# Moving the first batch's duplicate-token count to the scalar engine with sign sums, and rescheduling the idle-row, lead and slot steps across the engines

A Trainium2 kernel in raw Bass, reviewed for correctness before it was run.

## The reference

~~~python
import numpy as np
import jax
import jax.numpy as jnp
def _softmax(x, axis=-1):
    return jax.nn.softmax(x, axis=axis)
def _gelu(x):
    return jax.nn.gelu(x, approximate=True)
def _silu(x):
    return jax.nn.silu(x)
def _sigmoid(x):
    return jax.nn.sigmoid(x)
def _layernorm(x, axis=-1, eps=1e-05):
    m = jnp.mean(x, axis=axis, keepdims=True)
    v = jnp.var(x, axis=axis, keepdims=True)
    return (x - m) / jnp.sqrt(v + eps)
def _scatter_add(tgt, idx, src, axis=0):
    return tgt.at[idx].add(src)
def _segment_sum(src, seg, n):
    return jax.ops.segment_sum(src, seg, n)
kernel_name = 'mk_adaln_ffn_d1_seqx_r2_032373'
def setup_inputs(seed: int=0):
    np.random.seed(seed)
    _w = jnp.asarray
    def _rec_inputs():
        import jax
        import jax.numpy as jnp
        _rk = jax.random.key(seed)
        x = -0.000125 + 0.9999 * jax.random.normal(jax.random.fold_in(_rk, 1), (2, 2048, 512), jnp.float32)
        _lenS = 2048 - jax.random.randint(jax.random.fold_in(_rk, 7), (2,), 0, max(1, 2048 // 4) + 1, jnp.int32)
        _lenS2 = 2048 - jax.random.randint(jax.random.fold_in(_rk, 8), (2,), 0, max(1, 2048 // 4) + 1, jnp.int32)
        cond_1024 = jax.random.uniform(jax.random.fold_in(_rk, 11), (2, 512), jnp.float32, 0.0, 0.999927)
        return (x, cond_1024)
    x, cond_1024 = _rec_inputs()
    def _L0_cond_setup():
        import jax, jax.numpy as jnp
        import numpy as np
        DT = 0.001
        key = jax.random.key(seed)
        k1, k2 = jax.random.split(key)
        inputs = jax.random.normal(k1, (16, 1024, 512), dtype=jnp.float32)
        initial_state = jax.random.uniform(k2, (16, 512), dtype=jnp.float32)
        return {'inputs': inputs, 'initial_state': initial_state}
    _L0_cond_all = _L0_cond_setup()
    _L0_cond_in = {k: v for k, v in _L0_cond_all.items() if k in ()}
    del _L0_cond_all
    def _L0_ffn_setup():
        import jax, jax.numpy as jnp
        import numpy as np
        B, S, D = (4, 1024, 512)
        N_EXPERTS, EXPERT_SIZE = (16, 128)
        WIDTH = N_EXPERTS * EXPERT_SIZE
        key = jax.random.key(seed)
        k_x, k_w1, k_w2, k_g = jax.random.split(key, 4)
        x = jax.random.normal(k_x, (B, S, D), dtype=jnp.float32)
        w1 = jax.random.normal(k_w1, (D, WIDTH), dtype=jnp.float32) / np.sqrt(D).astype(np.float32)
        b1 = jnp.zeros((WIDTH,), dtype=jnp.float32)
        w2 = jax.random.normal(k_w2, (WIDTH, D), dtype=jnp.float32) / np.sqrt(WIDTH).astype(np.float32)
        b2 = jnp.zeros((D,), dtype=jnp.float32)
        return {'x': x, 'w1': w1, 'b1': b1, 'w2': w2, 'b2': b2}
    _L0_ffn_all = _L0_ffn_setup()
    _L0_ffn_in = {k: v for k, v in _L0_ffn_all.items() if k in ('w1', 'b1', 'w2', 'b2')}
    del _L0_ffn_all
    return {'x': x, 'cond_1024': cond_1024, 'L0_ffn_w1': _L0_ffn_in['w1'], 'L0_ffn_b1': _L0_ffn_in['b1'], 'L0_ffn_w2': _L0_ffn_in['w2'], 'L0_ffn_b2': _L0_ffn_in['b2']}
def reference(x, cond_1024, L0_ffn_w1, L0_ffn_b1, L0_ffn_w2, L0_ffn_b2):
    import jax
    import jax.numpy as jnp
    def _L0_cond_ref(inputs, initial_state):
        import jax, jax.numpy as jnp
        import numpy as np
        DT = 0.001
        rates = jax.nn.relu(inputs) * DT
        c = initial_state[:, None, :] + jnp.cumsum(rates, axis=1)
        fl = jnp.floor(c)
        prev = jnp.concatenate([jnp.floor(initial_state)[:, None, :], fl[:, :-1, :]], axis=1)
        spikes = fl - prev
        return spikes / DT
    def _L0_ffn_ref(x, w1, b1, w2, b2):
        import jax, jax.numpy as jnp
        import numpy as np
        B, S, D = (4, 1024, 512)
        N_EXPERTS, EXPERT_SIZE = (16, 128)
        WIDTH = N_EXPERTS * EXPERT_SIZE
        h = jax.nn.relu(jnp.einsum('bsd,dw->bsw', x, w1) + b1)
        return jnp.einsum('bsw,wd->bsd', h, w2) + b2
    x = x + _L0_ffn_ref(_L0_cond_ref(x, cond_1024), L0_ffn_w1, L0_ffn_b1, L0_ffn_w2, L0_ffn_b2)
    return x
_drawn_inputs = setup_inputs
def setup_inputs(seed=0):
    import zlib
    import numpy as np
    out = dict(_drawn_inputs(seed))
    spreads = {'L0_ffn_b1': (0.0, 0.8), 'L0_ffn_b2': (0.0, 0.8)}
    factors = {}
    for name, (base, spread) in spreads.items():
        noise = np.random.default_rng([zlib.crc32(name.encode()), seed]).standard_normal(out[name].shape)
        drawn = base * np.exp(spread * noise) if base else spread * noise
        out[name] = jnp.asarray(drawn.astype(out[name].dtype))
    for name, factor in factors.items():
        out[name] = (out[name] * factor).astype(out[name].dtype)
    return out
~~~

## The kernel before

This version passed the check below.

Parts that the change does not touch are left out, as marked.

~~~python
from contextlib import ExitStack
import numpy as np
import concourse.bass as bass
from concourse import mybir
ALU = mybir.AluOpType
ACT = mybir.ActivationFunctionType
AXIS = mybir.AxisListType
F32 = mybir.dt.float32
BF16 = mybir.dt.bfloat16
I32 = mybir.dt.int32
P = 128
DT = 0.001
PER_DT = float(np.float32(1.0 / float(np.float32(DT))))
def spike_ffn(nc, x, x_turned, cond, cond_cols, w1, w_pairs, b1_cols, b2, out):
    B, S, D = x.shape
    F = w1.shape[1]
    BLK = S // P
    DC = D // P
    FC = F // P
    NE = B * DC
    ROWS = B * S
    XQ = 4
    TQ = BLK // XQ
    XH = 8
    TH = BLK // XH
    WQ = 4
    STRIP = 32
    STRIPS = P // STRIP
    BY_HAND = 9
    WARM = 8
    FAR = 4.0 * ROWS
    NOT_FIRST = 1024.0
    assert BLK == 16 and D == 512 and B == 2 and F == 2048
    x_blk = x.rearrange("b (p t) d -> b p t d", t=BLK)
    out_blk = out.rearrange("b (p t) d -> b p t d", t=BLK)
    out_rows = out.rearrange("b s d -> (b s) d")
    x_rows = x.rearrange("b s d -> (b s) d")
    x_sixteen = x_turned.rearrange("b d (k t) -> (b d k) t", t=BLK)
    def piece(q):
        return slice(q * TQ, (q + 1) * TQ)
    with ExitStack() as ctx:
        def sb(name, shape, dt=F32):
            return ctx.enter_context(nc.sbuf_tensor(name, shape, dt))
        def sem(name):
            return ctx.enter_context(nc.semaphore(name))
        def psum(name):
            return ctx.enter_context(nc.psum_tensor(name, [P, 512], F32))
        x_sb = [sb(f"x_sb{b}", [P, BLK, D]) for b in range(B)]
        w_sb = sb("w_sb", [P, FC, 2, D])
        w1_sb = sb("w1_sb", [P, DC, F])
        total_two = [sb(f"total_two{b}", [P, TH, D]) for b in range(B)]
        total = [sb(f"total{b}", [P, D]) for b in range(B)]
        block_sum = sb("block_sum", [P, B, DC, P + 1])
        under = [sb(f"under{b}", [P, DC, P]) for b in range(B)]
        idle_part = sb("idle_part", [P, D])
        idle_base = sb("idle_base", [P, D])
        idle_row = sb("idle_row", [P, D])
        b2_row = sb("b2_row", [P, D])
        weigh = sb("weigh", [P, 7 * P], BF16)
        same = sb("same", [P, D], BF16)
        hot = sb("hot", [P, NE, P])
        spk_t = sb("spk_t", [P, DC, P])
        ident = sb("ident", [P, P])
        upper = sb("upper", [P, P])
        up_to = sb("up_to", [P, P])
        ones = sb("ones", [P, P])
        token_keep = sb("token_keep", [P, DC * BLK], BF16)
        b1_col = sb("b1_col", [P, FC])
        relu_b1 = sb("relu_b1", [P, FC])
        minus_relu_b1 = sb("minus_relu_b1", [P, FC])
        start_c = sb("start_c", [P, NE])
        goal = sb("goal", [P, 2, NE])
        half_ulp = sb("half_ulp", [P, 2, NE])
# ... lines 74 to 79 left out
        theta_sum = sb("theta_sum", [P, 2, NE])
        part_i = sb("part_i", [P, 1], I32)
        strip_i = sb("strip_i", [P, 1], I32)
        strip_first = sb("strip_first", [P, 1])
# ... lines 84 to 171 left out
        totals_ready = sem("totals_ready")
        totals_summed = sem("totals_summed")
        blocks_compared = sem("blocks_compared")
        sums_ready = sem("sums_ready")
        idle_part_cleared = sem("idle_part_cleared")
        b2_first_in = sem("b2_first_in")
        idle_part_ready = sem("idle_part_ready")
        sixteen_listed = sem("sixteen_listed")
        sixteen_got = [sem(f"sixteen_got{b}") for b in range(B)]
        token_ready = sem("token_ready")
        token_spread = sem("token_spread")
        met_counted = sem("met_counted")
        leads_ready = sem("leads_ready")
        leads_before = sem("leads_before")
        slot_ready = sem("slot_ready")
        hot_ready = sem("hot_ready")
        slots_found = sem("slots_found")
        singles_listed = sem("singles_listed")
        general_listed = sem("general_listed")
        general_got = sem("general_got")
        odd_ready = sem("odd_ready")
        checks_summed = sem("checks_summed")
        redo_ready = sem("redo_ready")
        strip_first_ready = sem("strip_first_ready")
        strips_summed = sem("strips_summed")
        strips_copied = sem("strips_copied")
        idle_summed = sem("idle_summed")
# ... lines 199 to 225 left out
        def along(ap, m):
            return ap.rearrange("p (o k) -> p o k", o=1).to_broadcast([P, m, ap.shape[1]])
        def own(b):
            return slice(b * DC, (b + 1) * DC)
        def redo_count(eng):
# ... lines 231 to 233 left out
        def _(sp):
# ... lines 235 to 260 left out
            for m in range(11, FC):
                load_pair(m)
            sp.dma_start(b2_row[:, :], b2.rearrange("(o d) -> o d", o=1).to_broadcast([P, D])).then_inc(b2_in, 16)
            for i in range(WQ):
                part = slice(i * (F // WQ), (i + 1) * (F // WQ))
# ... lines 266 to 276 left out
        def _(pool):
            steps = [0]
            def chain(ins):
                steps[0] += 1
                ins.then_inc(pool_step, 1)
                pool.wait_ge(pool_step, steps[0])
            chain(pool.memset(ones[:, :], 1.0))
            pool.sem_inc(ones_ready, 1)
            chain(pool.memset(ident[:, :], 0.0))
            chain(pool.memset(weigh[:, :], NOT_FIRST))
            pool.iota(part_i[:, :], pattern=[[1, 1]], base=0, channel_multiplier=1).then_inc(const_ready, 1)
            pool.iota(slot_i[:, :], pattern=[[1, P]], base=1, channel_multiplier=0).then_inc(const_ready, 1)
            pool.iota(sixteen_i[:, :], pattern=[[P * P, NE]], base=0, channel_multiplier=P).then_inc(const_ready, 1)
            pool.affine_select(out=up_to[:, :], in_=ones[:, :], compare_op=ALU.is_ge, fill=0.0, base=0,
                               pattern=[[1, P]], channel_multiplier=-1).then_inc(const_ready, 1)
            pool.wait_ge(first_columns_ready, 1)
            pool.affine_select(out=ident[:, :], in_=ident[:, :], compare_op=ALU.not_equal, fill=1.0, base=0,
                               pattern=[[-1, P]], channel_multiplier=1).then_inc(const_ready, 1)
            pool.affine_select(out=upper[:, :], in_=ones[:, :], compare_op=ALU.is_gt, fill=0.0, base=0,
                               pattern=[[1, P]], channel_multiplier=-1).then_inc(const_ready, 1)
            pool.affine_select(out=weigh[:, :], in_=weigh[:, :], compare_op=ALU.is_gt, fill=1.0, base=3 * P,
                               pattern=[[-1, 7 * P]], channel_multiplier=1).then_inc(const_ready, 1)
            last_row = pool.to_reg(ROWS - 1)
            for b in range(B):
                pool.wait_ge(sixteen_listed, b + 1)
                for c in range(DC):
                    col = b * DC + c
                    pool.indirect_dma_start(out=rates[:, col, :], out_offset=None, in_=x_sixteen,
                                            in_offset=bass.IndirectOffsetOnAxis(ap=sixteen_at[:, col:col + 1], axis=0)
                                            ).then_inc(sixteen_got[b], 16)
            def add_row(to, row):
# ... lines 308 to 310 left out
            def add_idle(b, begin, end):
                for t in range(begin, end):
                    last = pool.tensor_tensor(x_sb[b][:, t, :], x_sb[b][:, t, :], idle_row[:, :], ALU.add)
                    if t % TQ == TQ - 1:
                        last.then_inc(idle_added[b][t // TQ], 1)
            pool.wait_ge(idle_copied, 1)
            pool.wait_ge(reading_psum, 1)
# ... lines 318 to 341 left out
            with pool.If(redo > 1):
                pool.wait_ge(singles_scattered, 16 * NE)
                pool.wait_ge(general_scattered, 16)
                pool.dma_start(own_init, cond.rearrange("(o b) d -> o b d", o=1).to_broadcast([P, B, D])).then_inc(
                    again_init_in, 16)
                for b in range(B):
                    with pool.Fori(1, redo) as tile:
# ... lines 349 to 355 left out
                        pool.indirect_dma_start(out=out_rows,
                                                out_offset=bass.IndirectOffsetOnAxis(ap=own_at_i[:, :], axis=0),
                                                in_=own_row, in_offset=None, bounds_check=last_row,
                                                oob_is_err=False).then_inc(again_scattered, 16)
                        pool.wait_ge(again_scattered, tile * 16 + b * BLK * 16)
                        pool.sem_inc(passed, 1)
# ... lines 362 to 364 left out
        def _(act):
            steps = [0]
            def chain(ins):
                steps[0] += 1
                ins.then_inc(act_step, 1)
                act.wait_ge(act_step, steps[0])
            act.dma_start(b1_col[:, :], b1_cols).then_inc(b1_in, 16)
            def table_chunk(m, part):
                act.wait_ge(w_in[m], 16)
                weights = table_hidden[:, m, part]
                chain(act.activation(weights, weights, ACT.Relu, bias=b1_col[:, m:m + 1], scale=PER_DT))
                act.activation(weights, weights, ACT.Identity, bias=minus_relu_b1[:, m:m + 1]).then_inc(table_hidden_ready, 1)
            def copy_sums(b):
                act.wait_ge(blocks_compared, b + 1)
                act.activation(block_sum[:, b, :, 1:P + 1], ps_turn[:, :].rearrange("p (c k) -> p c k", c=DC),
                               ACT.Copy).then_inc(sums_ready, 1)
            act.wait_ge(idle_part_cleared, 1)
            act.dma_start(idle_part[0:1, :], b2.rearrange("(o d) -> o d", o=1)).then_inc(b2_first_in, 16)
            act.wait_ge(b1_in, 16)
            act.activation(relu_b1[:, :], b1_col[:, :], ACT.Relu).then_inc(relu_b1_ready, 1)
            act.wait_ge(b1_ready, 1)
            for c in range(1, DC):
                table_chunk(0, slice(c * P, (c + 1) * P))
            for half in range(2):
                table_chunk(1, slice(half * 2 * P, (half + 1) * 2 * P))
            for m in range(2, FC):
                table_chunk(m, slice(0, D))
                if m == 6:
                    copy_sums(0)
                if m == 11:
                    copy_sums(1)
            act.wait_ge(strips_summed, 1)
            act.activation(idle_base[:, :], ps_idle[:, :], ACT.Copy).then_inc(strips_copied, 1)
            act.wait_ge(idle_summed, 1)
            act.activation(idle_row[:, :], ps_idle[:, :], ACT.Copy).then_inc(idle_copied, 1)
            def relu_hidden(m, summed, count, ready):
                act.wait_ge(summed, count)
                act.activation(hidden[m], ps_hidden[m % 2][:, 0:P], ACT.Relu,
                               bias=b1_col[:, m:m + 1], scale=PER_DT).then_inc(ready, 1)
            for m in range(FC):
                relu_hidden(m, hidden_summed, m + 1, hidden_ready)
                if 1 <= m <= DC:
                    act.activation(table_row[m - 1], ps_table[m - 1][:, :], ACT.Copy).then_inc(table_rows_ready, 1)
            act.wait_ge(redo_ready, 1)
            redo = redo_count(act)
            with act.If(redo > 1):
                for b in range(B):
                    with act.Fori(1, redo) as tile:
                        act.wait_ge(again_spk_turned, tile + b * BLK)
                        act.activation(spk_t[:, :, :], ps_small[:, :].rearrange("p (c k) -> p c k", c=DC),
                                       ACT.Copy).then_inc(again_spk_copied, 1)
                        for m in range(FC):
                            relu_hidden(m, again_hidden_summed, tile * FC + (b * BLK * FC - FC + m + 1),
                                        again_hidden_ready)
                    act.sem_inc(passed, 1)
                act.sem_inc(passed, 1)
            act.sem_inc(passed, 1)
        @block.vector
        def _(dve):
# ... lines 424 to 435 left out
            def first_columns():
                dve.wait_ge(b1_in, 16)
                dve.tensor_scalar(minus_relu_b1[:, :], b1_col[:, :], -1.0, 0.0, ALU.mult, ALU.min).then_inc(b1_ready, 1)
                dve.wait_ge(w_in[0], 16)
                weights = table_hidden[:, 0, 0:P]
                chain(dve.tensor_scalar(weights, weights, PER_DT, b1_col[:, 0:1], ALU.mult, ALU.add))
                dve.wait_ge(b1_ready, 1)
                dve.tensor_scalar(weights, weights, 0.0, minus_relu_b1[:, 0:1], ALU.max, ALU.add).then_inc(
                    first_columns_ready, 1)
            def idle_by_hand(m):
                if m == 0:
                    dve.wait_ge(relu_b1_ready, 1)
                    dve.wait_ge(b2_first_in, 16)
                dve.wait_ge(w_in[m] if m > 0 else w2_first_in, 16)
                step = dve.scalar_tensor_tensor(out=idle_part[:, :], in0=w2_sb[:, m, :], scalar=relu_b1[:, m:m + 1],
                                                in1=idle_part[:, :], op0=ALU.mult, op1=ALU.add)
                if m < BY_HAND - 1:
                    chain(step)
                else:
                    step.then_inc(idle_part_ready, 1)
            def rise_levels():
                dve.wait_ge(start_in, 16)
                chain(dve.tensor_copy(start_t[:, :, :], along(start_c[:, :], 2)))
                chain(dve.tensor_tensor(below[:, :, :], start_t[:, :, :], goal[:, :, :], ALU.subtract))
                chain(dve.tensor_tensor(below[:, :, :], below[:, :, :], half_ulp[:, :, :], ALU.add))
                dve.tensor_scalar(theta_p[:, :, :], below[:, :, :], -(1.0 - 2.0 ** -24), None, ALU.mult)
                chain(dve.tensor_scalar(theta_q[:, :, :], below[:, :, :], -1.0, None, ALU.mult))
                chain(dve.scalar_tensor_tensor(out=theta[:, :, :], in0=theta_q[:, :, :], scalar=2.0 ** -24 * (1 + 2.0 ** -10),
                                               in1=theta_q[:, :, :], op0=ALU.mult, op1=ALU.add))
                for guess in (theta_q, theta_p):
                    chain(dve.tensor_tensor(theta_c[:, :, :], guess[:, :, :], start_t[:, :, :], ALU.add))
                    chain(dve.tensor_tensor(theta_c[:, :, :], theta_c[:, :, :], goal[:, :, :], ALU.is_ge))
                    chain(dve.copy_predicated(theta[:, :, :], theta_c[:, :, :].bitcast(I32), guess[:, :, :]))
                chain(dve.tensor_scalar(theta_sum[:, :, :], theta[:, :, :], PER_DT, None, ALU.mult))
                chain(dve.tensor_scalar(some[:, :], theta[:, 0, :], 0.0, None, ALU.is_gt))
            def names():
                dve.wait_ge(const_ready, 3)
                chain(dve.tensor_copy(slot_name[:, :], slot_i[:, :]))
                chain(dve.tensor_copy(sixteen_f[:, :], sixteen_i[:, :]))
                chain(dve.tensor_scalar(strip_i[:, :], part_i[:, :], STRIP - 1, None, ALU.bitwise_and))
                dve.tensor_scalar(strip_first[:, :], strip_i[:, :], 0.0, None, ALU.is_equal).then_inc(strip_first_ready, 1)
            def block_totals(b, begin, end):
                for h in range(begin, end):
                    dve.wait_ge(x_in[b][h], 16)
                    tokens = x_sb[b][:, h * TH:(h + 1) * TH, :]
                    if h == 0:
                        chain(dve.tensor_scalar(total_two[b][:, :, :], tokens, 0.0, None, ALU.max))
                    else:
                        chain(dve.scalar_tensor_tensor(out=total_two[b][:, :, :], in0=tokens, scalar=0.0,
                                                       in1=total_two[b][:, :, :], op0=ALU.max, op1=ALU.add))
                if end == XH:
                    dve.tensor_tensor(total[b][:, :], total_two[b][:, 0, :], total_two[b][:, 1, :], ALU.add).then_inc(
                        totals_ready, 1)
            def find_blocks(b):
                mine = own(b)
                dve.wait_ge(totals_summed, b + 1)
                chain(dve.tensor_tensor(under[b][:, :, :], ps_turn[:, :].rearrange("p (c k) -> p c k", c=DC),
                                        over(theta_sum[:, 0, mine], P), ALU.is_lt))
                dve.sem_inc(blocks_compared, 1)
                chain(dve.tensor_reduce(blocks_under[:, mine], under[b][:, :, :], AXIS.X, ALU.add))
                dve.scalar_tensor_tensor(out=sixteen_at[:, mine], in0=blocks_under[:, mine], scalar=float(P - 1),
                                         in1=sixteen_f[:, mine], op0=ALU.min, op1=ALU.add).then_inc(sixteen_listed, 1)
            def find_bases(b):
                mine = own(b)
                dve.wait_ge(sums_ready, b + 1)
                chain(dve.scalar_tensor_tensor(out=valid[:, mine], in0=blocks_under[:, mine], scalar=P - 0.5,
                                               in1=some[:, mine], op0=ALU.is_lt, op1=ALU.mult))
                chain(dve.scalar_tensor_tensor(out=under[b][:, :, :], in0=under[b][:, :, :], scalar=DT,
                                               in1=block_sum[:, b, :, 1:P + 1], op0=ALU.mult, op1=ALU.mult))
                dve.tensor_scalar(far[:, mine], valid[:, mine], -FAR, FAR + 1.0 + b * S, ALU.mult, ALU.add)
                chain(dve.tensor_reduce(sum_at[:, mine], under[b][:, :, :], AXIS.X, ALU.max))
                chain(dve.scalar_tensor_tensor(out=token_base[:, mine], in0=blocks_under[:, mine], scalar=float(BLK),
                                               in1=far[:, mine], op0=ALU.mult, op1=ALU.add))
            def find_tokens(b):
                mine = own(b)
                flat = rates[:, mine, :].rearrange("p e t -> p (e t)")
                dve.wait_ge(sixteen_got[b], 16 * DC)
                chain(dve.tensor_scalar(flat, flat, 0.0, DT, ALU.max, ALU.mult))
                chain(dve.tensor_tensor_scan(climb[:, mine, :].rearrange("p e t -> p (e t)"), token_keep[:, :], flat, 0.0,
                                             ALU.mult, ALU.add))
                chain(dve.tensor_tensor(climb[:, mine, :], climb[:, mine, :], over(sum_at[:, mine], BLK), ALU.add))
                chain(dve.tensor_tensor(under_16[:, mine, :], climb[:, mine, :], over(theta[:, 0, mine], BLK), ALU.is_lt))
                chain(dve.tensor_reduce(tokens_under[:, mine], under_16[:, mine, :], AXIS.X, ALU.add))
                chain(dve.scalar_tensor_tensor(out=token[:, mine], in0=tokens_under[:, mine], scalar=BLK - 1.0,
                                               in1=token_base[:, mine], op0=ALU.min, op1=ALU.add))
                dve.sem_inc(token_ready, 1)
            def count_met(b):
                dve.wait_ge(token_spread, b + 1)
                dve.wait_ge(const_ready, 7)
                if b == B - 1:
                    dve.sem_inc(reading_psum, 1)
                for c in range(DC):
                    col = b * DC + c
                    chain(dve.scalar_tensor_tensor(out=same[:, :], in0=ps_spread[b][:, :], scalar=token[:, col:col + 1],
                                                   in1=weigh[:, (3 - c) * P:(7 - c) * P], op0=ALU.is_equal, op1=ALU.mult,
                                                   accum_out=met[:, col:col + 1]))
                dve.sem_inc(met_counted, 1)
            def find_leads(b):
                mine = own(b)
                chain(dve.scalar_tensor_tensor(out=is_first[:, mine], in0=met[:, mine], scalar=NOT_FIRST - 0.5,
                                               in1=valid[:, mine], op0=ALU.is_lt, op1=ALU.mult))
                chain(dve.scalar_tensor_tensor(out=leads[:, mine], in0=met[:, mine], scalar=1.5,
                                               in1=is_first[:, mine], op0=ALU.is_gt, op1=ALU.mult))
                chain(dve.tensor_tensor_scan(leads_run[:, mine], ones[:, 0:DC], leads[:, mine], 0.0, ALU.mult, ALU.add))
                dve.sem_inc(leads_ready, 1)
            def find_slots(b):
                mine = own(b)
                dve.wait_ge(leads_before, b + 1)
                chain(dve.scalar_tensor_tensor(out=slot[:, mine], in0=leads_run[:, mine], scalar=ps_small[:, b:b + 1],
                                               in1=leads[:, mine], op0=ALU.add, op1=ALU.mult))
                chain(dve.tensor_tensor(hot[:, mine, :], over(slot[:, mine], P), along(slot_name[:, :], DC), ALU.is_equal))
                dve.sem_inc(hot_ready, 1)
            def list_singles():
                chain(dve.tensor_tensor(single[:, :], is_first[:, :], leads[:, :], ALU.subtract))
                chain(dve.tensor_scalar(not_single[:, :], single[:, :], -FAR, FAR - 1.0, ALU.mult, ALU.add))
                dve.tensor_tensor(to_single[:, :], token[:, :], not_single[:, :], ALU.add).then_inc(singles_listed, 1)
            def first_spikes():
                dve.wait_ge(slots_found, 1)
                chain(dve.tensor_tensor(spk_t[:, :, :], over(token[:, own(0)], P), along(ps_slots[:, 0:P], DC), ALU.is_equal))
            def second_spikes():
                dve.wait_ge(slots_found, 2)
                for c in range(DC):
# ... lines 558 to 560 left out
                    if c < DC - 1:
                        last.then_inc(dve_step, 1)
                steps[0] += DC - 1
                last.then_inc(spk_ready, 1)
            def find_odd():
                dve.tensor_tensor(over_two[:, :].rearrange("p (b c) -> p b c", b=B), block_sum[:, :, :, P],
# ... lines 567 to 582 left out
            def judge():
# ... lines 584 to 586 left out
                chain(dve.tensor_scalar(redo_f[:, :], redo_f[:, :], 0.5, float(BLK), ALU.is_gt, ALU.mult))
                dve.tensor_scalar(redo_i[:, :], redo_f[:, :], 1.0, None, ALU.add).then_inc(redo_ready, 1)
            def add_idle(b, begin, end):
                dve.wait_ge(idle_copied, 1)
                tokens = x_sb[b][:, begin:end, :]
                last = dve.tensor_tensor(tokens, tokens, along(ps_idle[:, :], end - begin), ALU.add)
                if end % TQ == 0:
                    last.then_inc(idle_added[b][end // TQ - 1], 1)
            first_columns()
            idle_by_hand(0)
# ... lines 597 to 599 left out
            block_totals(0, 0, 2)
            idle_by_hand(2)
            block_totals(0, 2, 4)
            idle_by_hand(3)
            block_totals(0, 4, 6)
            idle_by_hand(4)
            block_totals(0, 6, XH)
            idle_by_hand(5)
            block_totals(1, 0, 1)
            find_blocks(0)
            idle_by_hand(6)
            block_totals(1, 1, 3)
            idle_by_hand(7)
            block_totals(1, 3, 5)
            find_bases(0)
            block_totals(1, 5, 6)
            idle_by_hand(8)
            block_totals(1, 6, XH)
            find_blocks(1)
            find_tokens(0)
            find_bases(1)
            count_met(0)
            find_leads(0)
            dve.wait_ge(idle_copied, 1)
            dve.sem_inc(reading_psum, 1)
            add_idle(0, 0, 4)
            find_tokens(1)
            find_slots(0)
            count_met(1)
            find_leads(1)
            first_spikes()
            find_slots(1)
            dve.sem_inc(reading_psum, 1)
            add_idle(0, 4, 8)
            second_spikes()
            add_idle(0, 8, 12)
            add_idle(1, 0, 4)
            add_idle(1, 4, 8)
            list_singles()
            list_general()
            find_odd()
            count_crowd()
            judge()
            dve.wait_ge(general_got, 16)
            dve.wait_ge(b2_in, 16)
            chain(dve.tensor_tensor(general_x[:, :], general_x[:, :], b2_row[:, :], ALU.add))
            dve.wait_ge(out_summed, 1)
# ... lines 647 to 704 left out
        def _(pe):
            def parts_ready(m, end):
                if m == 0:
                    return end - 1
                return DC - 1 + (end + 1) // 2 if m == 1 else DC + m
            def table_part(m, begin, end):
                if m == 0 and end == 1:
                    pe.wait_ge(first_columns_ready, 1)
# ... lines 713 to 716 left out
                for c in range(begin, end):
                    last = pe.matmul(ps_table[c][:, :], table_hidden[:, m, c * P:(c + 1) * P], w2_sb[:, m, :],
                                     start=(m == 0), stop=(m == FC - 1))
                if end == DC:
                    last.then_inc(table_summed, 1)
            def table_chunk(m):
                table_part(m, 0, DC)
            def add_strips(begin, end):
                pe.wait_ge(relu_b1_ready, 1)
                for k in range(begin, end):
                    m = BY_HAND + k
                    strip = slice(k % STRIPS * STRIP, (k % STRIPS + 1) * STRIP)
                    if m < FC:
                        pe.wait_ge(w_in[m], 16)
                        pe.matmul(ps_idle[strip, :], relu_b1[:, m:m + 1].to_broadcast([P, STRIP]), w2_sb[:, m, :],
                                  start=(k < STRIPS), stop=(m > FC - STRIPS))
                    else:
                        pe.wait_ge(idle_part_ready, 1)
                        pe.matmul(ps_idle[strip, :], ones[:, 0:STRIP], idle_part[:, :],
                                  start=False, stop=True).then_inc(strips_summed, 1)
            def join_strips():
                pe.wait_ge(strips_copied, 1)
                pe.wait_ge(strip_first_ready, 1)
                pe.matmul(ps_idle[:, :], strip_first[:, 0:1].to_broadcast([P, P]), idle_base[:, :],
                          start=True, stop=True).then_inc(idle_summed, 1)
            def sum_totals(b):
                pe.wait_ge(totals_ready, b + 1)
                if b > 0:
                    pe.wait_ge(sums_ready, b)
                else:
                    pe.wait_ge(const_ready, 4)
                for c in range(DC):
                    last = pe.matmul(ps_turn[:, c * P:(c + 1) * P], total[b][:, c * P:(c + 1) * P], up_to[:, :],
                                     start=True, stop=True)
                last.then_inc(totals_summed, 1)
            def spread_tokens(b):
                pe.wait_ge(token_ready, b + 1)
                if b == 0:
                    pe.wait_ge(const_ready, 5)
                else:
                    pe.wait_ge(sums_ready, B)
                for c in range(DC):
                    col = b * DC + c
                    last = pe.transpose(ps_spread[b][:, c * P:(c + 1) * P], token[:, col:col + 1].to_broadcast([P, P]), ident[:, :])
                last.then_inc(token_spread, 1)
            def count_leads(b):
                pe.wait_ge(leads_ready, b + 1)
                pe.wait_ge(const_ready, 6)
                last = pe.matmul(ps_small[:, b:b + 1], upper[:, :], leads_run[:, (b + 1) * DC - 1:(b + 1) * DC],
                                 start=True, stop=(b == 0))
                if b > 0:
                    last = pe.matmul(ps_small[:, b:b + 1], ones[:, :], leads_run[:, DC - 1:DC], start=False, stop=True)
                last.then_inc(leads_before, 1)
            def sum_checks():
                pe.wait_ge(odd_ready, 1)
                pe.wait_ge(table_rows_ready, DC)
                pe.matmul(ps_checks[:, 0:2], ones[:, :], checks[:, :], start=True, stop=True).then_inc(checks_summed, 1)
            def find_slots(b):
                pe.wait_ge(hot_ready, b + 1)
                if b == 0:
                    pe.wait_ge(met_counted, 1)
                for c in range(DC):
                    col = b * DC + c
                    last = pe.matmul(ps_slots[:, b * P:(b + 1) * P], token[:, col:col + 1].to_broadcast([P, P]),
                                     hot[:, col, :], start=(c == 0), stop=(c == DC - 1))
                last.then_inc(slots_found, 1)
            def first_layer(ready, base):
                for m in range(FC):
                    if m >= 2:
                        pe.wait_ge(ready, base + m - 1)
                    for c in range(DC):
                        last = pe.matmul(ps_hidden[m % 2][:, 0:P], w1_sb[:, c, m * P:(m + 1) * P],
                                         spk_t[:, c, :], start=(c == 0), stop=(c == DC - 1))
                    yield last
            def second_layer(ready, base):
                for m in range(FC):
                    pe.wait_ge(ready, base + m + 1)
                    last = pe.matmul(ps_out[:, :], hidden[m], w2_sb[:, m, :], start=(m == 0), stop=(m == FC - 1))
                return last
            pe.wait_ge(ones_ready, 1)
            for _ in range(WARM):
                pe.matmul(ps_small[:, 0:P], ones[:, :], ones[:, :], start=True, stop=True)
            for c in range(DC):
                table_part(0, c, c + 1)
            table_part(1, 0, 2)
            table_part(1, 2, DC)
            for m in range(2, 6):
                table_chunk(m)
            sum_totals(0)
            for m in range(6, 9):
                table_chunk(m)
            table_chunk(9)
            table_part(10, 0, 3)
            sum_totals(1)
            table_part(10, 3, DC)
            table_chunk(11)
            spread_tokens(0)
            add_strips(0, FC - BY_HAND + 1)
            table_part(12, 0, 1)
            join_strips()
            table_part(12, 1, 3)
            count_leads(0)
            table_part(12, 3, DC)
            table_part(13, 0, 3)
            spread_tokens(1)
            table_part(13, 3, DC)
            find_slots(0)
            table_part(14, 0, 3)
            count_leads(1)
            table_part(14, 3, DC)
            table_part(15, 0, 1)
            find_slots(1)
            table_part(15, 1, DC)
            pe.wait_ge(spk_ready, 1)
            for i in range(WQ):
                pe.wait_ge(w1_in[i], 16)
            for last in first_layer(hidden_ready, 0):
                last.then_inc(hidden_summed, 1)
            sum_checks()
            second_layer(hidden_ready, 0).then_inc(out_summed, 1)
            pe.wait_ge(redo_ready, 1)
            redo = redo_count(pe)
            with pe.If(redo > 1):
                pe.wait_ge(row_ready, 1)
                for b in range(B):
                    for c in range(DC):
                        pe.transpose(ps_turn[:, c * P:(c + 1) * P], block_sum[:, b, c, 0:P], ident[:, :])
                    for c in range(DC):
                        last = pe.transpose(ps_met[:, c * P:(c + 1) * P], block_sum[:, b, c, 1:P + 1], ident[:, :])
                    last.then_inc(again_turned, 1)
                    with pe.Fori(1, redo) as tile:
                        pe.wait_ge(again_spk_ready, tile + b * BLK)
                        for c in range(DC):
                            last = pe.transpose(ps_small[:, c * P:(c + 1) * P], own_spk[:, c * P:(c + 1) * P], ident[:, :])
                        last.then_inc(again_spk_turned, 1)
                        pe.wait_ge(again_spk_copied, tile + b * BLK)
                        base = tile * FC + (b * BLK * FC - FC)
                        for last in first_layer(again_hidden_ready, base):
                            last.then_inc(again_hidden_summed, 1)
                        second_layer(again_hidden_ready, base).then_inc(again_out_summed, 1)
                    pe.sem_inc(passed, 1)
                pe.sem_inc(passed, 1)
            pe.sem_inc(passed, 1)
def kernel(**inputs):
# ... lines 861 to 865 left out
    B, S, D = x.shape
# ... lines 867 to 877 left out
    for name, value in layouts.items():
        a = np.ascontiguousarray(value)
        arrays[f"in_{name}"] = a
        args.append(nc.dram_tensor(f"in_{name}", a.shape, mybir.dt.from_np(a.dtype), kind="ExternalInput").ap())
    out = nc.dram_tensor("out", (B, S, D), mybir.dt.float32, kind="ExternalOutput").ap()
# ... lines 883 to 886 left out
~~~

## The change

The vector engine is the busy one, so batch 0's comparison of spike tokens moves to the scalar engine. Each token gets a small fraction that encodes its channel order. Three Sign activations with row sums then give the number of equal tokens and the number of earlier equal tokens. Four more of the idle-row products go to the vector engine, and the lead, slot and spike steps of both batches are grouped so that the tensor engine keeps working on the table.

~~~diff
--- before.py
+++ after.py
@@ -25,9 +25,9 @@
     TH = BLK // XH
     WQ = 4
     STRIP = 32
     STRIPS = P // STRIP
-    BY_HAND = 9
+    BY_HAND = 13
     WARM = 8
     FAR = 4.0 * ROWS
     NOT_FIRST = 1024.0
     assert BLK == 16 and D == 512 and B == 2 and F == 2048
@@ -57,8 +57,16 @@
         idle_row = sb("idle_row", [P, D])
         b2_row = sb("b2_row", [P, D])
         weigh = sb("weigh", [P, 7 * P], BF16)
         same = sb("same", [P, D], BF16)
+        signs = sb("signs", [P, D], BF16)
+        order_i = sb("order_i", [P, DC], I32)
+        order = sb("order", [P, DC])
+        mark = sb("mark", [P, DC])
+        minus_levels = sb("minus_levels", [P, 3, DC])
+        sign_sums = sb("sign_sums", [P, 3, DC])
+        behind = sb("behind", [P, DC])
+        alike = sb("alike", [P, DC])
         hot = sb("hot", [P, NE, P])
         spk_t = sb("spk_t", [P, DC, P])
         ident = sb("ident", [P, P])
         upper = sb("upper", [P, P])
@@ -180,8 +188,10 @@
         sixteen_got = [sem(f"sixteen_got{b}") for b in range(B)]
         token_ready = sem("token_ready")
         token_spread = sem("token_spread")
         met_counted = sem("met_counted")
+        levels_ready = sem("levels_ready")
+        signs_summed = sem("signs_summed")
         leads_ready = sem("leads_ready")
         leads_before = sem("leads_before")
         slot_ready = sem("slot_ready")
         hot_ready = sem("hot_ready")
@@ -285,8 +295,9 @@
             chain(pool.memset(ident[:, :], 0.0))
             chain(pool.memset(weigh[:, :], NOT_FIRST))
             pool.iota(part_i[:, :], pattern=[[1, 1]], base=0, channel_multiplier=1).then_inc(const_ready, 1)
             pool.iota(slot_i[:, :], pattern=[[1, P]], base=1, channel_multiplier=0).then_inc(const_ready, 1)
+            pool.iota(order_i[:, :], pattern=[[P, DC]], base=0, channel_multiplier=1).then_inc(const_ready, 1)
             pool.iota(sixteen_i[:, :], pattern=[[P * P, NE]], base=0, channel_multiplier=P).then_inc(const_ready, 1)
             pool.affine_select(out=up_to[:, :], in_=ones[:, :], compare_op=ALU.is_ge, fill=0.0, base=0,
                                pattern=[[1, P]], channel_multiplier=-1).then_inc(const_ready, 1)
             pool.wait_ge(first_columns_ready, 1)
@@ -392,12 +403,22 @@
                 if m == 6:
                     copy_sums(0)
                 if m == 11:
                     copy_sums(1)
+            def sum_signs(c):
+                for k in range(3):
+                    last = act.activation(signs[:, :], ps_met[:, :], ACT.Sign, bias=minus_levels[:, k, c:c + 1],
+                                          accum_out=sign_sums[:, k, c:c + 1])
+                last.then_inc(signs_summed, 1)
             act.wait_ge(strips_summed, 1)
             act.activation(idle_base[:, :], ps_idle[:, :], ACT.Copy).then_inc(strips_copied, 1)
+            act.wait_ge(token_spread, 1)
+            act.wait_ge(levels_ready, 1)
+            sum_signs(0)
             act.wait_ge(idle_summed, 1)
             act.activation(idle_row[:, :], ps_idle[:, :], ACT.Copy).then_inc(idle_copied, 1)
+            for c in range(1, DC):
+                sum_signs(c)
             def relu_hidden(m, summed, count, ready):
                 act.wait_ge(summed, count)
                 act.activation(hidden[m], ps_hidden[m % 2][:, 0:P], ACT.Relu,
                                bias=b1_col[:, m:m + 1], scale=PER_DT).then_inc(ready, 1)
@@ -468,11 +489,12 @@
                     chain(dve.copy_predicated(theta[:, :, :], theta_c[:, :, :].bitcast(I32), guess[:, :, :]))
                 chain(dve.tensor_scalar(theta_sum[:, :, :], theta[:, :, :], PER_DT, None, ALU.mult))
                 chain(dve.tensor_scalar(some[:, :], theta[:, 0, :], 0.0, None, ALU.is_gt))
             def names():
-                dve.wait_ge(const_ready, 3)
+                dve.wait_ge(const_ready, 4)
                 chain(dve.tensor_copy(slot_name[:, :], slot_i[:, :]))
                 chain(dve.tensor_copy(sixteen_f[:, :], sixteen_i[:, :]))
+                chain(dve.tensor_copy(order[:, :], order_i[:, :]))
                 chain(dve.tensor_scalar(strip_i[:, :], part_i[:, :], STRIP - 1, None, ALU.bitwise_and))
                 dve.tensor_scalar(strip_first[:, :], strip_i[:, :], 0.0, None, ALU.is_equal).then_inc(strip_first_ready, 1)
             def block_totals(b, begin, end):
                 for h in range(begin, end):
@@ -517,25 +539,39 @@
                 chain(dve.tensor_tensor(under_16[:, mine, :], climb[:, mine, :], over(theta[:, 0, mine], BLK), ALU.is_lt))
                 chain(dve.tensor_reduce(tokens_under[:, mine], under_16[:, mine, :], AXIS.X, ALU.add))
                 chain(dve.scalar_tensor_tensor(out=token[:, mine], in0=tokens_under[:, mine], scalar=BLK - 1.0,
                                                in1=token_base[:, mine], op0=ALU.min, op1=ALU.add))
+                if b == 0:
+                    chain(dve.scalar_tensor_tensor(out=mark[:, :], in0=order[:, :], scalar=2.0 ** -10, in1=token[:, mine],
+                                                   op0=ALU.mult, op1=ALU.add))
                 dve.sem_inc(token_ready, 1)
+            def name_levels():
+                mine = own(0)
+                dve.tensor_scalar(minus_levels[:, 0, :], token[:, mine], -1.0, 0.25, ALU.mult, ALU.add)
+                dve.tensor_scalar(minus_levels[:, 1, :], token[:, mine], -1.0, -0.75, ALU.mult, ALU.add)
+                dve.tensor_scalar(minus_levels[:, 2, :], mark[:, :], -1.0, None, ALU.mult).then_inc(levels_ready, 1)
+            def compare_marks():
+                dve.wait_ge(signs_summed, DC)
+                dve.tensor_tensor(alike[:, :], sign_sums[:, 0, :], sign_sums[:, 1, :], ALU.subtract)
+                chain(dve.tensor_tensor(behind[:, :], sign_sums[:, 0, :], sign_sums[:, 2, :], ALU.subtract))
+                dve.sem_inc(met_counted, 1)
             def count_met(b):
                 dve.wait_ge(token_spread, b + 1)
-                dve.wait_ge(const_ready, 7)
+                dve.wait_ge(const_ready, 8)
                 if b == B - 1:
                     dve.sem_inc(reading_psum, 1)
                 for c in range(DC):
                     col = b * DC + c
                     chain(dve.scalar_tensor_tensor(out=same[:, :], in0=ps_spread[b][:, :], scalar=token[:, col:col + 1],
                                                    in1=weigh[:, (3 - c) * P:(7 - c) * P], op0=ALU.is_equal, op1=ALU.mult,
                                                    accum_out=met[:, col:col + 1]))
-                dve.sem_inc(met_counted, 1)
             def find_leads(b):
                 mine = own(b)
-                chain(dve.scalar_tensor_tensor(out=is_first[:, mine], in0=met[:, mine], scalar=NOT_FIRST - 0.5,
+                chain(dve.scalar_tensor_tensor(out=is_first[:, mine], in0=behind[:, :] if b == 0 else met[:, mine],
+                                               scalar=2.0 if b == 0 else NOT_FIRST - 0.5,
                                                in1=valid[:, mine], op0=ALU.is_lt, op1=ALU.mult))
-                chain(dve.scalar_tensor_tensor(out=leads[:, mine], in0=met[:, mine], scalar=1.5,
+                chain(dve.scalar_tensor_tensor(out=leads[:, mine], in0=alike[:, :] if b == 0 else met[:, mine],
+                                               scalar=3.0 if b == 0 else 1.5,
                                                in1=is_first[:, mine], op0=ALU.is_gt, op1=ALU.mult))
                 chain(dve.tensor_tensor_scan(leads_run[:, mine], ones[:, 0:DC], leads[:, mine], 0.0, ALU.mult, ALU.add))
                 dve.sem_inc(leads_ready, 1)
             def find_slots(b):
@@ -614,25 +650,30 @@
             find_bases(0)
             block_totals(1, 5, 6)
             idle_by_hand(8)
             block_totals(1, 6, XH)
+            idle_by_hand(9)
+            idle_by_hand(10)
             find_blocks(1)
             find_tokens(0)
+            name_levels()
+            idle_by_hand(11)
+            idle_by_hand(12)
             find_bases(1)
-            count_met(0)
-            find_leads(0)
             dve.wait_ge(idle_copied, 1)
             dve.sem_inc(reading_psum, 1)
             add_idle(0, 0, 4)
             find_tokens(1)
+            count_met(1)
+            compare_marks()
+            find_leads(0)
+            find_leads(1)
             find_slots(0)
-            count_met(1)
-            find_leads(1)
+            find_slots(1)
             first_spikes()
-            find_slots(1)
             dve.sem_inc(reading_psum, 1)
+            second_spikes()
             add_idle(0, 4, 8)
-            second_spikes()
             add_idle(0, 8, 12)
             add_idle(1, 0, 4)
             add_idle(1, 4, 8)
             list_singles()
@@ -732,9 +773,9 @@
                                   start=(k < STRIPS), stop=(m > FC - STRIPS))
                     else:
                         pe.wait_ge(idle_part_ready, 1)
                         pe.matmul(ps_idle[strip, :], ones[:, 0:STRIP], idle_part[:, :],
-                                  start=False, stop=True).then_inc(strips_summed, 1)
+                                  start=(k < STRIPS), stop=True).then_inc(strips_summed, 1)
             def join_strips():
                 pe.wait_ge(strips_copied, 1)
                 pe.wait_ge(strip_first_ready, 1)
                 pe.matmul(ps_idle[:, :], strip_first[:, 0:1].to_broadcast([P, P]), idle_base[:, :],
@@ -743,26 +784,27 @@
                 pe.wait_ge(totals_ready, b + 1)
                 if b > 0:
                     pe.wait_ge(sums_ready, b)
                 else:
-                    pe.wait_ge(const_ready, 4)
+                    pe.wait_ge(const_ready, 5)
                 for c in range(DC):
                     last = pe.matmul(ps_turn[:, c * P:(c + 1) * P], total[b][:, c * P:(c + 1) * P], up_to[:, :],
                                      start=True, stop=True)
                 last.then_inc(totals_summed, 1)
             def spread_tokens(b):
                 pe.wait_ge(token_ready, b + 1)
                 if b == 0:
-                    pe.wait_ge(const_ready, 5)
+                    pe.wait_ge(const_ready, 6)
                 else:
                     pe.wait_ge(sums_ready, B)
                 for c in range(DC):
                     col = b * DC + c
-                    last = pe.transpose(ps_spread[b][:, c * P:(c + 1) * P], token[:, col:col + 1].to_broadcast([P, P]), ident[:, :])
+                    last = pe.transpose(ps_spread[b][:, c * P:(c + 1) * P],
+                                        (mark[:, c:c + 1] if b == 0 else token[:, col:col + 1]).to_broadcast([P, P]), ident[:, :])
                 last.then_inc(token_spread, 1)
             def count_leads(b):
                 pe.wait_ge(leads_ready, b + 1)
-                pe.wait_ge(const_ready, 6)
+                pe.wait_ge(const_ready, 7)
                 last = pe.matmul(ps_small[:, b:b + 1], upper[:, :], leads_run[:, (b + 1) * DC - 1:(b + 1) * DC],
                                  start=True, stop=(b == 0))
                 if b > 0:
                     last = pe.matmul(ps_small[:, b:b + 1], ones[:, :], leads_run[:, DC - 1:DC], start=False, stop=True)
@@ -810,24 +852,23 @@
             sum_totals(1)
             table_part(10, 3, DC)
             table_chunk(11)
             spread_tokens(0)
+            table_part(12, 0, 1)
             add_strips(0, FC - BY_HAND + 1)
-            table_part(12, 0, 1)
+            table_part(12, 1, 2)
             join_strips()
-            table_part(12, 1, 3)
+            table_part(12, 2, DC)
+            table_chunk(13)
+            spread_tokens(1)
+            table_chunk(14)
+            table_part(15, 0, 1)
             count_leads(0)
-            table_part(12, 3, DC)
-            table_part(13, 0, 3)
-            spread_tokens(1)
-            table_part(13, 3, DC)
+            count_leads(1)
+            table_part(15, 1, 2)
             find_slots(0)
-            table_part(14, 0, 3)
-            count_leads(1)
-            table_part(14, 3, DC)
-            table_part(15, 0, 1)
             find_slots(1)
-            table_part(15, 1, DC)
+            table_part(15, 2, DC)
             pe.wait_ge(spk_ready, 1)
             for i in range(WQ):
                 pe.wait_ge(w1_in[i], 16)
             for last in first_layer(hidden_ready, 0):
~~~

## The check

The check is the build for the chip, then a run in the instruction-level simulator with its race detector on. The run must end, and the outputs must be finite and agree with the reference within bounds. The ways it can end:

A. it passes
B. a data race: two accesses to the same memory (SBUF, PSUM or DRAM) that nothing orders, a PSUM bank conflict among them
C. a semaphore race: a wait that different increments can meet, or an increment or clear that is not ordered with a wait and can change what the wait sees
D. deadlock or hang: instructions wait on each other for ever, whether the build finds the cycle, the simulator stops, or the run times out
E. NaN or inf turns up in an output or on the way
F. wrong values: finite, but they differ from the reference by more than the check allows
G. a read of memory that was never written or still holds another tile's data, or an access out of bounds
H. the build refuses the kernel: no space, an operand or instruction that the hardware rules do not allow, or a check of the builder such as low-precision accumulation
I. the chip stops the program with an error

## The review, before the run

**Sign arithmetic.** `mark = order * 2**-10 + token`, with order 0..511, so the fraction is at most 0.499. Valid batch 0 tokens stay at or below 2048, where fp32 steps are 2^-12 or finer, so marks are exact.
- Level 0 separates `token_j >= token_i`, and level 1 separates `token_j >= token_i + 1`. So `alike` is twice the number of equal tokens, and `> 3.0` means two or more.
- `behind` is 1 + 2·(earlier equals), and `< 2.0` means first. It needs Sign(0) to be 0 or +1.
- Invalid tokens lie above 16384, where marks round to 2^-9. They add equally to all three sums, and `valid` masks their own rows.
- The order matches `weigh`, which tests `j < c*P + p`. This is safe.

**`const_ready`.** The new iota is third. Visible waits move from 3, 4, 5, 6, 7 to 4, 5, 6, 7, 8, which matches names, up_to, ident, upper and weigh.

**Idle row.** With BY_HAND = 13, k runs 0..3 over m = 13, 14, 15 and the by-hand part. Each strip gets one matmul, and `start=(k < STRIPS)` is true for all four. `idle_part_ready` comes after `idle_by_hand(12)`. This is safe.

**Progress.** The scalar engine waits for `strips_summed`, `token_spread` 1, `levels_ready` and `idle_summed`. None of these needs `signs_summed`. `reading_psum` still reaches 3. `met_counted` now reaches only 1, and the one visible wait asks for 1. No cycle found.

**`ps_met`.** The visible waits indicate that `ps_spread[0]` and `ps_slots` share this bank. The tensor engine reuses it after `met_counted`, which follows `dve.wait_ge(signs_summed, DC)`. This is safe.

**`signs`.** Twelve activations overwrite it with no wait between them. Nothing reads it and the engine is in order, so this is a lesser doubt.

**Vector-engine order against PSUM banks.** This deserves the least trust. The old order was find_slots(0), count_met(1), find_leads(1), first_spikes, find_slots(1). It also kept two banks apart:
- `leads_ready` 2 came after `find_slots(0)` had read `ps_small[:, 0:1]`. So `count_leads(1)` could not write the bank during that read.
- `hot_ready` 2 came after the chained `first_spikes` had read `ps_slots[:, 0:P]`. So the tensor engine's `find_slots(1)` could not write `ps_slots[:, P:2P]` during that read.

The new order is find_leads(0), find_leads(1), find_slots(0), find_slots(1), first_spikes, and both edges are gone.

After `leads_ready` 2, the tensor engine may issue `count_leads(1)` into `ps_small[:, 1:2]`. At the same time the vector engine passes `dve.wait_ge(leads_before, b + 1)` at 1 and reads `ps_small[:, 0:1]`.

Later `hot_ready` is already 2 when `first_spikes` passes `dve.wait_ge(slots_found, 1)`. It then reads 128 columns, repeated four times, while four matmuls of `find_slots(1)` write the neighbouring 128 columns. Nothing sits between the two `find_slots` calls on the tensor engine, so the overlap is likely in time as well as unordered.

The columns are disjoint, but each pair shares one bank and all quadrants. The Trainium skill's PSUM page says that two engines in one bank and quadrant collide even at disjoint columns, with no arbitration. The old code respects this even for reads: `copy_sums` waits for `blocks_compared`, which separates a scalar read of `ps_turn` from a vector read. Waiting for `leads_before` 2 before `find_slots(0)`, and for `slots_found` 2 before `first_spikes`, would close both gaps.

**Residual risks.** SBUF is near full and gains about 1.2 KB per partition. The batch 0 half of `met` is no longer written, and a hidden line might read it.

A 9%, B 78%, C 1%, D 2%, E 1%, F 3%, G 2%, H 4%, I 0%

Forecast: B

## The result

The version failed with a data race.

~~~text
RaceCondition: Single-core race (core 0)
WRITE(signs) without proper synchronization with prior op WRITE(signs) which is Activation instruction #45, but this WRITE is only synchronized with Activation instructions through #42.
Prior Instruction I-355 : ACT Activation wait:S[levels_ready]>=1 out=[dt.bfloat16@signs_set:[[512, 128], [1, 512]], dt.float32@sign_sums_set:[[12, 128], [1, 1]]] in=[dt.float32@ps_met_set:[[512, 128], [1, 512]], dt.float32@minus_levels_set:[[12, 128], [1, 1]], 1, 0] func=ActivationFunctionType.Sign 
Current Instruction I-356 : ACT Activation out=[dt.bfloat16@signs_set:[[512, 128], [1, 512]], dt.float32@sign_sums_set+4:[[12, 128], [1, 1]]] in=[dt.float32@ps_met_set:[[512, 128], [1, 512]], dt.float32@minus_levels_set+4:[[12, 128], [1, 1]], 1, 0] func=ActivationFunctionType.Sign 
~~~

## The repair

A later version passed the same check. Against the failing version:

~~~diff
--- before.py
+++ after.py
@@ -400,21 +400,21 @@
                 table_chunk(1, slice(half * 2 * P, (half + 1) * 2 * P))
             for m in range(2, FC):
                 table_chunk(m, slice(0, D))
                 if m == 6:
                     copy_sums(0)
                 if m == 11:
                     copy_sums(1)
             def sum_signs(c):
                 for k in range(3):
-                    last = act.activation(signs[:, :], ps_met[:, :], ACT.Sign, bias=minus_levels[:, k, c:c + 1],
-                                          accum_out=sign_sums[:, k, c:c + 1])
-                last.then_inc(signs_summed, 1)
+                    chain(act.activation(signs[:, :], ps_met[:, :], ACT.Sign, bias=minus_levels[:, k, c:c + 1],
+                                         accum_out=sign_sums[:, k, c:c + 1]))
+                act.sem_inc(signs_summed, 1)
             act.wait_ge(strips_summed, 1)
             act.activation(idle_base[:, :], ps_idle[:, :], ACT.Copy).then_inc(strips_copied, 1)
             act.wait_ge(token_spread, 1)
             act.wait_ge(levels_ready, 1)
             sum_signs(0)
             act.wait_ge(idle_summed, 1)
             act.activation(idle_row[:, :], ps_idle[:, :], ACT.Copy).then_inc(idle_copied, 1)
             for c in range(1, DC):
                 sum_signs(c)
@@ -570,29 +570,29 @@
                                                scalar=2.0 if b == 0 else NOT_FIRST - 0.5,
                                                in1=valid[:, mine], op0=ALU.is_lt, op1=ALU.mult))
                 chain(dve.scalar_tensor_tensor(out=leads[:, mine], in0=alike[:, :] if b == 0 else met[:, mine],
                                                scalar=3.0 if b == 0 else 1.5,
                                                in1=is_first[:, mine], op0=ALU.is_gt, op1=ALU.mult))
                 chain(dve.tensor_tensor_scan(leads_run[:, mine], ones[:, 0:DC], leads[:, mine], 0.0, ALU.mult, ALU.add))
                 dve.sem_inc(leads_ready, 1)
             def find_slots(b):
                 mine = own(b)
-                dve.wait_ge(leads_before, b + 1)
+                dve.wait_ge(leads_before, B)
                 chain(dve.scalar_tensor_tensor(out=slot[:, mine], in0=leads_run[:, mine], scalar=ps_small[:, b:b + 1],
                                                in1=leads[:, mine], op0=ALU.add, op1=ALU.mult))
                 chain(dve.tensor_tensor(hot[:, mine, :], over(slot[:, mine], P), along(slot_name[:, :], DC), ALU.is_equal))
                 dve.sem_inc(hot_ready, 1)
             def list_singles():
                 chain(dve.tensor_tensor(single[:, :], is_first[:, :], leads[:, :], ALU.subtract))
                 chain(dve.tensor_scalar(not_single[:, :], single[:, :], -FAR, FAR - 1.0, ALU.mult, ALU.add))
                 dve.tensor_tensor(to_single[:, :], token[:, :], not_single[:, :], ALU.add).then_inc(singles_listed, 1)
             def first_spikes():
-                dve.wait_ge(slots_found, 1)
+                dve.wait_ge(slots_found, B)
                 chain(dve.tensor_tensor(spk_t[:, :, :], over(token[:, own(0)], P), along(ps_slots[:, 0:P], DC), ALU.is_equal))
             def second_spikes():
                 dve.wait_ge(slots_found, 2)
                 for c in range(DC):
                     last = dve.scalar_tensor_tensor(out=spk_t[:, c, :], in0=ps_slots[:, P:2 * P],
                                                     scalar=token[:, DC + c:DC + c + 1], in1=spk_t[:, c, :],
                                                     op0=ALU.is_equal, op1=ALU.add)
                     if c < DC - 1:
                         last.then_inc(dve_step, 1)
@@ -663,22 +663,23 @@
             dve.sem_inc(reading_psum, 1)
             add_idle(0, 0, 4)
             find_tokens(1)
             count_met(1)
             compare_marks()
             find_leads(0)
             find_leads(1)
             find_slots(0)
             find_slots(1)
+            dve.sem_inc(reading_psum, 1)
+            add_idle(0, 4, 6)
             first_spikes()
-            dve.sem_inc(reading_psum, 1)
             second_spikes()
-            add_idle(0, 4, 8)
+            add_idle(0, 6, 8)
             add_idle(0, 8, 12)
             add_idle(1, 0, 4)
             add_idle(1, 4, 8)
             list_singles()
             list_general()
             find_odd()
             count_crowd()
             judge()
             dve.wait_ge(general_got, 16)
~~~

## Which parts matter

Each of these was run through the same check:

- the repair without its part at lines 672 to 675 (from `first_spikes()`) of the failing version: passed the check
- only the part of the repair at lines 409 to 411 (from `last = act.activation(signs[:, :], ps_met[:, :], ACT.Sign, bias=minus_`) of the failing version: failed with a data race ("PsumBankConflict: PSUM bank conflict (core 0): PE WRITE(ps_small) and the earlier DVE READ(ps_small) both use PSUM bank 2, partitions 0-31, and nothing orders them: the earlier instruction is DVE instruction #107 and engine PE is only synchronized with DVE instructions through #106. Two engines may not access one 2048-byte PSUM bank within the same 32-partition quadrant at the same time, reads included and whether or not their bytes overlap (here partitions 0-127 on DVE and 0-127 on PE): the bank is one single-ported RAM per partition and the hardware do")
- the repair without its part at lines 579 to 579 (from `dve.wait_ge(leads_before, b + 1)`) of the failing version: failed with a data race ("PsumBankConflict: PSUM bank conflict (core 0): PE WRITE(ps_small) and the earlier DVE READ(ps_small) both use PSUM bank 2, partitions 0-31, and nothing orders them: the earlier instruction is DVE instruction #107 and engine PE is only synchronized with DVE instructions through #106. Two engines may not access one 2048-byte PSUM bank within the same 32-partition quadrant at the same time, reads included and whether or not their bytes overlap (here partitions 0-127 on DVE and 0-127 on PE): the bank is one single-ported RAM per partition and the hardware do")
- the repair without its part at lines 589 to 589 (from `dve.wait_ge(slots_found, 1)`) of the failing version: failed with a data race ("PsumBankConflict: PSUM bank conflict (core 0): DVE READ(ps_met) and the earlier PE WRITE(ps_met) both use PSUM bank 1, partitions 0-31, and nothing orders them: the earlier instruction is PE instruction #102 and engine DVE is only synchronized with PE instructions through #98. Two engines may not access one 2048-byte PSUM bank within the same 32-partition quadrant at the same time, reads included and whether or not their bytes overlap (here partitions 0-127 on PE and 0-127 on DVE): the bank is one single-ported RAM per partition and the hardware does not")
- only the part of the repair at lines 579 to 579 (from `dve.wait_ge(leads_before, b + 1)`) of the failing version: failed with a data race, as before
- only the part of the repair at lines 589 to 589 (from `dve.wait_ge(slots_found, 1)`) of the failing version: failed with a data race, as before

## Why

**The reported fault.** `sum_signs` issues three Sign activations per call. Each writes all of `signs[:, :]`, and none waits for the one before. Only the last carries an increment (`last.then_inc(signs_summed, 1)`).

The message names the first two of them. Prior I-355 writes `sign_sums` at offset 0, so k = 0, c = 0. Current I-356 writes `sign_sums_set+4`; with DC = 4 and a row of 12, that is k = 1, c = 0.

The numbers in the message can be counted from the printed scalar-engine block:
- Two DMA starts and the `relu_b1` activation make 3.
- Nineteen `table_chunk` calls (3 for m = 0, 2 for m = 1, 14 for m = 2..15) make 38.
- Two `copy_sums` and the `idle_base` copy make 3.

That is 44, so the first Sign activation is #45, as the message says. The `idle_base` copy is then #44 and the last Identity is #43. The last chained Relu, in `table_chunk(15, ...)`, is #42. No later wait before I-356 reaches a later completion of the scalar engine than its `act.wait_ge(act_step, steps[0])` does. So I-356 is ordered only through #42, and #45 is still open to the checker.

**Two more faults of the same letter lay behind it.** Both need the new vector-engine order find_leads(0), find_leads(1), find_slots(0), find_slots(1), first_spikes. The first also needs the new tensor-engine order, in which `count_leads(1)` no longer comes after `find_slots(0)` and its wait for `hot_ready` 1.

- `ps_small`: `leads_ready` reaches 2 before `find_slots(0)` reads `ps_small[:, 0:1]`. So `count_leads(1)` may write column 1 of the same bank beside that read. The run with only lines 409 to 411 repaired, and the run that leaves out only line 579, both stop here. The pair #107 and #106 fits the slot operation of `find_slots(0)` and the scan of `find_leads(1)` just before it.
- `ps_met`, the bank that holds the `ps_slots` columns: `first_spikes` waits for `slots_found` 1, so the matmuls of `find_slots(1)` may write beside its read. Count the printed tensor-engine instructions: 8 warm-up, 62 table, 8 totals, 8 transposes, 4 strips, 1 join and 3 lead matmuls make 94. `find_slots(0)` takes #95 to #98 and `find_slots(1)` #99 to #102. The run without line 589 reports exactly #102 against "through #98".

**The repair.**
- Lines 409 to 411 put each Sign activation through `chain`, so each completes before the next one is issued. `act.sem_inc(signs_summed, 1)` then comes after the last chained wait. This is a real order. The values in `signs` were never at stake, since nothing printed reads it.
- Line 579, `dve.wait_ge(leads_before, B)`, holds both slot steps until both lead counts have been written. `count_leads(1)` waits for `leads_ready` 2, which the vector engine raises earlier in its code, and the repaired version passed, so the wait closes no cycle.
- Line 589, `dve.wait_ge(slots_found, B)`, holds `first_spikes` until both slot sums are written. `hot_ready` 2 comes earlier in vector-engine code.
- Lines 672 to 675, which move `reading_psum` and split `add_idle(0, 4, 8)`, are not part of the cure. The repair without them passed.

The first three parts with the failing version's order therefore pass this check. No proper subset of those three passed in any run shown: 409 to 411 alone, 579 alone and 589 alone all failed. So did the full repair without 579, and without 589. The full repair without 409 to 411 was not run.

The evidence does not settle whether a separate scratch row per activation would have satisfied the check in place of the chain (not run).

## On a chip

For the reported race nothing shown says a chip would go wrong: no printed line reads `signs`, so the order of its writes changes no result. The two PSUM conflicts behind it would do harm if the accesses overlap in time. The PSUM page of the Trainium skill says the hardware neither arbitrates nor stalls, raises an error status, and mostly gives the colliding reader wrong data.

## The review in hindsight

The letter was right. The place the review trusted least held two real conflicts: the runs report both, and the two waits it proposed are lines 579 and 589 of the repair.

The fault reported first was a different one, and the review had it in hand and set it aside: "Nothing reads it and the engine is in order, so this is a lesser doubt." It gave weight to issue order on one engine and to the buffer being unread, and neither satisfied the checker.

The code argued against both. The scalar block defines `chain` to wait on its own completions, and `table_chunk` uses it between two activations on the same `weights`. The closest precedent is `count_met`. Its scratch `same` is overwritten four times with no reader printed, and every write there is chained. `sum_signs` has the same form without the chain.

Counting back to the last `act_step` wait would have shown that no wait covers the first Sign activation when the second is issued.

## What to carry to other kernels

When work moves to another engine, carry over the ordering of its scratch outputs too. Here the race detector refused two writes to one buffer by the scalar engine with no wait between them, although nothing printed reads that buffer.
When steps are regrouped, list the orderings that the old sequence gave for free, and check every PSUM bank by bank and quadrant rather than by column. A wait for the first of two results may have to become a wait for both.
One race report can hide others: curing only the first one here exposed the next.
